# A change to a kernel

A Trainium2 kernel in raw Bass. Each change is traced through the code before it is run; then its result is given, and at the end why.

## The reference

~~~python
import numpy as np
import jax
import jax.numpy as jnp
def _softmax(x, axis=-1):
    return jax.nn.softmax(x, axis=axis)
def _gelu(x):
    return jax.nn.gelu(x, approximate=True)
def _silu(x):
    return jax.nn.silu(x)
def _sigmoid(x):
    return jax.nn.sigmoid(x)
def _layernorm(x, axis=-1, eps=1e-05):
    m = jnp.mean(x, axis=axis, keepdims=True)
    v = jnp.var(x, axis=axis, keepdims=True)
    return (x - m) / jnp.sqrt(v + eps)
def _scatter_add(tgt, idx, src, axis=0):
    return tgt.at[idx].add(src)
def _segment_sum(src, seg, n):
    return jax.ops.segment_sum(src, seg, n)
kernel_name = 'mk_adj_preln_d1_adj_r2_455312'
def setup_inputs(seed: int=0):
    np.random.seed(seed)
    _w = jnp.asarray
    def _rec_inputs():
        import jax
        import jax.numpy as jnp
        _gk = jax.random.key(seed)
        x = -0.0005207 + 1.001 * jax.random.normal(jax.random.fold_in(_gk, 1), (8192, 128), jnp.float32)
        _a = jax.random.bernoulli(jax.random.fold_in(_gk, 2), 0.000976562, (8192, 8192))
        _a = jnp.logical_or(_a, jnp.eye(8192, dtype=bool))
        _af = _a.astype(jnp.float32)
        _af = _af * jax.random.uniform(jax.random.fold_in(_gk, 3), (8192, 8192), jnp.float32, 0.05, 1)
        adj = _af
        return (x, adj)
    x, adj = _rec_inputs()
    def _L0_gnn_setup():
        import jax, jax.numpy as jnp
        import numpy as np
        ALPHA = 0.1
        N, F = (8192, 128)
        key = jax.random.key(seed)
        k1, k2, k3 = jax.random.split(key, 3)
        x = jax.random.normal(k1, (N, F), dtype=jnp.float32)
        adj = jax.random.uniform(k2, (N, N), dtype=jnp.float32)
        h = jax.random.normal(k3, (N, F), dtype=jnp.float32)
        return {'x': x, 'adj': adj, 'h': h}
    _L0_gnn_all = _L0_gnn_setup()
    _L0_gnn_in = {k: v for k, v in _L0_gnn_all.items() if k in ('h',)}
    del _L0_gnn_all
    return {'x': x, 'adj': adj, 'L0_gnn_h': _L0_gnn_in['h']}
def reference(x, adj, L0_gnn_h):
    import jax
    import jax.numpy as jnp
    def _L0_gnn_ref(x, adj, h):
        import jax, jax.numpy as jnp
        import numpy as np
        ALPHA = 0.1
        N, F = (8192, 128)
        return (1.0 - ALPHA) * (adj @ x) + ALPHA * h
    h = jnp.maximum(_layernorm(x, axis=-1), 0.0)
    x = x + _L0_gnn_ref(h, adj, L0_gnn_h)
    return x
_drawn_inputs = setup_inputs
def setup_inputs(seed=0):
    import zlib
    import numpy as np
    out = dict(_drawn_inputs(seed))
    spreads = {}
    factors = {}
    for name, (base, spread) in spreads.items():
        noise = np.random.default_rng([zlib.crc32(name.encode()), seed]).standard_normal(out[name].shape)
        drawn = base * np.exp(spread * noise) if base else spread * noise
        out[name] = jnp.asarray(drawn.astype(out[name].dtype))
    for name, factor in factors.items():
        out[name] = (out[name] * factor).astype(out[name].dtype)
    return out
~~~

## The kernel

This version passes the check below.

~~~python
import concourse.bass as bass
from concourse import mybir
from contextlib import ExitStack
def gnn_layer_kernel(nc: bass.Bass, x: bass.AP, adj: bass.AP, L0_gnn_h: bass.AP, out: bass.AP):
    fp32 = mybir.dt.float32
    fp32r = mybir.dt.float32r
    ALU = mybir.AluOpType
    ACT = mybir.ActivationFunctionType
    ALPHA, EPS = 0.1, 1e-5
    P, QUAD = 128, 32
    N, F = x.shape
    NQ = P // QUAD
    CHUNK = 512
    CHUNKS = N // CHUNK
    BLOCKS = CHUNK // QUAD
    T = 2
    W = 512
    WINDOWS = N // NQ // W
    PAIRS = W // QUAD // 2
    CPAIRS = WINDOWS * PAIRS
    S = CHUNK // P
    LOADED = 16 * NQ
    ADJ_RING = 3
    PLAIN_RING = 2
    RAW_RING = 6
    HIGH_RING = 4
    ACC_RING = 4
    LOW_LAG = 3
    VECTOR_LAG = 2
    PIECE = [range(0, 2), range(2, 4), range(4, 8)]
    KINDS = ("PGGDGPGG" "PGGDGPGG" "PGGDGPDG" "PGGDGPGG")
    SPLIT_K = [k for k in range(CPAIRS) if KINDS[k] != "P"]
    PLAIN_K = [k for k in range(CPAIRS) if KINDS[k] == "P"]
    assert KINDS[-1] == "G" and len(KINDS) == CPAIRS
    WINDOW = [(0, 0), (1, 0), (2, 0), (3, 0), (0, 1), (1, 1), (2, 1), (0, 2),
              (1, 2), (2, 2), (0, 3), (3, 1), (3, 2), (1, 3), (4, 0), (4, 1),
              (2, 3), (4, 2), (5, 0), (3, 3), (5, 1), (5, 2), (4, 3), (6, 0),
              (6, 1), (5, 3), (6, 2), (7, 0), (6, 3), (7, 1), (7, 2), (7, 3)]
    WINDOW += [(u, w) for u in range(8, CHUNKS) for w in range(WINDOWS)]
    LAST = len(WINDOW) - 1
    ORDER = [(v, g) for v in range(len(WINDOW)) for g in range(PAIRS)]
    CHUNK_OF = [WINDOW[v][0] for v, _ in ORDER]
    K_OF = [WINDOW[v][1] * PAIRS + g for v, g in ORDER]
    PLACES = len(ORDER)
    LAST_KINDS = "PDGGDPGD"
    KIND = [KINDS[k] if v < LAST else LAST_KINDS[g] for (v, g), k in zip(ORDER, K_OF)]
    SPLITS = [s for s in range(PLACES) if KIND[s] != "P"]
    PLAINS = [s for s in range(PLACES) if KIND[s] == "P"]
    POOLS = [s for s in range(PLACES) if KIND[s] == "G"]
    VECTORS = [s for s in range(PLACES) if KIND[s] == "D"]
    NTH_SPLIT = {s: i for i, s in enumerate(SPLITS)}
    NTH_PLAIN = {s: i for i, s in enumerate(PLAINS)}
    NTH_POOL = {s: i for i, s in enumerate(POOLS)}
    NTH_VECTOR = {s: i for i, s in enumerate(VECTORS)}
    FIRST = {u: min(s for s in range(PLACES) if CHUNK_OF[s] == u) for u in range(CHUNKS)}
    END = {u: max(s for s in range(PLACES) if CHUNK_OF[s] == u) for u in range(CHUNKS)}
    GROUP = [range(0, 4), range(4, 8), range(8, 16), range(16, 24), range(24, 32)]
    MOMENTS_AT = [None, 1, 9, 26, 48]
    H_AT = [0, 4, 22, 41, 63]
    H_STEP = [1, 1, 2, 2, 2]
    GROUPS = len(GROUP)
    GROUP_OF = {k: lg for lg in range(GROUPS) for k in GROUP[lg]}
    MOST = 2 * max(len(group) for group in GROUP)
    MOMENTS_PLACE = {k: MOMENTS_AT[lg] + (lg > 1) * (k - GROUP[lg][0]) for k, lg in GROUP_OF.items() if lg > 0}
    ROOT_PLACE = [None] + [MOMENTS_PLACE[GROUP[lg][-1]] + 1 for lg in range(1, GROUPS)]
    SCALE_PLACE = [None] + [ROOT_PLACE[lg] + (lg > 1) for lg in range(1, GROUPS)]
    H_PLACE = {k: H_AT[lg] + H_STEP[lg] * (k - GROUP[lg][0]) for k, lg in GROUP_OF.items()}
    X_AFTER_WINDOW = {1: 2, 3: 3, 5: 4}
    ISSUE_AT = [1, 4]
    X_ISSUE_AT = [6, 7]
    TOGETHER_FROM = 14
    COPY_AFTER, BACK_AFTER, SUM_AFTER, WRITE_AFTER, STORE_AFTER = 5, 7, 11, 13, 14
    RESIDUAL_PLACE = [END[0] - WINDOWS * PAIRS] + [END[u] + STORE_AFTER for u in range(CHUNKS - 1)]
    adj_v = adj.rearrange("(u j r) (w q c) -> u q w r j c", j=BLOCKS, r=QUAD, q=NQ, w=WINDOWS)
    x_k = x.rearrange("(w q g c t) f -> q w c g t f", w=WINDOWS, q=NQ, c=QUAD, t=T)
    x_m = x.rearrange("(u p s) f -> u p s f", p=P, s=S)
    h_m = L0_gnn_h.rearrange("(u p s) f -> u p s f", p=P, s=S)
    out_m = out.rearrange("(u p s) f -> u p s f", p=P, s=S)
    ctx = ExitStack()
    with ctx:
        def sb(name, shape, dt=fp32):
            return ctx.enter_context(nc.sbuf_tensor(name, shape, dt))
        def ps(name, shape):
            return ctx.enter_context(nc.psum_tensor(name, shape, fp32))
        def sem(name):
            return ctx.enter_context(nc.semaphore(name))
        adj_sb = sb("adj_sb", [P, ADJ_RING, BLOCKS, W])
        plain_t = sb("plain_t", [P, PLAIN_RING, 2, CHUNK])
        raw_at = -(-nc.sbuf_base // 32) * 32
        raw_t = sb("raw_t", [P, RAW_RING, 2, CHUNK])
        a_lo = nc.alloc_sbuf_tensor_at("a_lo", [P, RAW_RING, 2, CHUNK], fp32r, offset=raw_at)
        a_hi = sb("a_hi", [P, HIGH_RING, 2, CHUNK], fp32r)
        h_at = -(-nc.sbuf_base // 32) * 32
        h_plain = sb("h_plain", [P, CPAIRS, 2, F])
        h_hi = nc.alloc_sbuf_tensor_at("h_hi", [P, CPAIRS, 2, F], fp32r, offset=h_at)
        h_lo = sb("h_lo", [P, len(SPLIT_K), 2, F], fp32r)
        acc_sb = sb("acc_sb", [P, CHUNK])
        x_res = sb("x_res", [P, CHUNK])
        h_res = sb("h_res", [P, CHUNK])
        ident = sb("ident", [P, P])
        eps = sb("eps", [P, 1])
        first_root = sb("first_root", [P, 1])
        moments = sb("moments", [P, 2, MOST, 3])
        root = sb("root", [P, 2, MOST])
        recip = sb("recip", [P, 2, MOST])
        var_eps = sb("var_eps", [P, MOST])
        minus_mean = sb("minus_mean", [P, MOST])
        newton = sb("newton", [P, MOST])
        rstd = sb("rstd", [P, 2, MOST])
        shift = sb("shift", [P, 2, MOST])
        acc = ps("acc", [P, ACC_RING, CHUNK])
        turned = ps("turned", [P, 2, CHUNK])
        back = ps("back", [P, 2, CHUNK])
        out_sb = acc_sb
        first_piece_loaded = [sem(f"first_piece_loaded{b}") for b in range(len(PIECE))]
        window_loaded = [sem(f"window_loaded{w}") for w in range(ADJ_RING)]
        x_loaded = [sem(f"x_loaded{lg}") for lg in range(GROUPS)]
        const_ready = sem("const_ready")
        ident_ready = sem("ident_ready")
        moments_ready = sem("moments_ready")
        root_ready = sem("root_ready")
        recip_ready = sem("recip_ready")
        scale_step = sem("scale_step")
        scales_ready = sem("scales_ready")
        h_ready = sem("h_ready")
        h_hi_ready = sem("h_hi_ready")
        h_lo_ready = sem("h_lo_ready")
        pair_turned = sem("pair_turned")
        a_hi_ready = sem("a_hi_ready")
        low_by_pool = sem("low_by_pool")
        low_by_vector = sem("low_by_vector")
        pair_fed = sem("pair_fed")
        low_used = sem("low_used")
        acc_copied = sem("acc_copied")
        turned_back = sem("turned_back")
        res_loaded = sem("res_loaded")
        res_summed = sem("res_summed")
        out_ready = sem("out_ready")
        out_stored = sem("out_stored")
        block = ctx.enter_context(nc.Block())
        def load_window(eng, quadrants, v):
            u, w = WINDOW[v]
            for q in quadrants:
                eng.dma_start(adj_sb[q * QUAD:(q + 1) * QUAD, v % ADJ_RING, :, :],
                              adj_v[u, q, w]).then_inc(window_loaded[v % ADJ_RING], 16)
        def load_first_piece(eng, quadrants, b):
            a, e = 2 * QUAD * PIECE[b][0], 2 * QUAD * (PIECE[b][-1] + 1)
            for q in quadrants:
                eng.dma_start(adj_sb[q * QUAD:(q + 1) * QUAD, 0, :, a:e],
                              adj_v[0, q, 0, :, :, a:e]).then_inc(first_piece_loaded[b], 16)
        def load_x(eng, quadrants, lg):
            a, b = GROUP[lg][0], GROUP[lg][-1] + 1
            for q in quadrants:
                eng.dma_start(h_plain[q * QUAD:(q + 1) * QUAD, a:b, :, :].rearrange("p (g k) t f -> p g (k t f)", k=T // 2),
                              x_k[q, a // PAIRS, :, a % PAIRS:a % PAIRS + b - a].rearrange("c g t f -> c g (t f)")).then_inc(x_loaded[lg], 16)
        def wait_window_free(eng, v):
            eng.wait_ge(pair_turned, (v - ADJ_RING + 1) * PAIRS)
        def wait_low(eng, s):
            if KIND[s] == "D":
                eng.wait_ge(low_by_vector, NTH_VECTOR[s] + 1)
            else:
                eng.wait_ge(low_by_pool, NTH_POOL[s] + 1)
        def tiles_of(lg):
            return 2 * len(GROUP[lg])
        def store(eng, quadrants, u):
            rows = slice(quadrants[0] * QUAD, (quadrants[-1] + 1) * QUAD)
            eng.wait_ge(out_ready, u + 1)
            eng.dma_start(out_m[u, rows], out_sb[rows, :].rearrange("p (s f) -> p s f", f=F)).then_inc(out_stored, 16)
        def load_residual(eng, quadrants, u, to, of):
            rows = slice(quadrants[0] * QUAD, (quadrants[-1] + 1) * QUAD)
            if u > 0:
                eng.wait_ge(out_ready, u)
            eng.dma_start(to[rows, :].rearrange("p (s f) -> p s f", f=F), of[u, rows]).then_inc(res_loaded, 16)
        @block.sync
        def _(sp):
            half = (0, 1)
            load_x(sp, half, 0)
            load_first_piece(sp, half, 0)
            load_x(sp, half, 1)
            load_first_piece(sp, half, 1)
            load_first_piece(sp, half, 2)
            load_window(sp, half, 1)
            load_x(sp, half, X_AFTER_WINDOW[1])
            load_window(sp, half, 2)
            for s in range(PLACES + STORE_AFTER + 1):
                for v in range(ADJ_RING, len(WINDOW)):
                    if s == (v - ADJ_RING + 1) * PAIRS:
                        wait_window_free(sp, v)
                        load_window(sp, half, v)
                        if v in X_AFTER_WINDOW:
                            load_x(sp, half, X_AFTER_WINDOW[v])
                for u in range(CHUNKS):
                    if s == END[u] + STORE_AFTER:
                        store(sp, half, u)
                    if s == RESIDUAL_PLACE[u]:
                        load_residual(sp, half, u, x_res, x_m)
                        load_residual(sp, half, u, h_res, h_m)
            sp.wait_ge(out_stored, 32 * CHUNKS)
        @block.gpsimd
        def _(pool):
            steps = [0]
            def step(ins):
                steps[0] += 1
                ins.then_inc(scale_step, 1)
                pool.wait_ge(scale_step, steps[0])
            def layernorm_scales(lg):
                i, n = lg % 2, tiles_of(lg)
                if lg > 0:
                    pool.wait_ge(scales_ready, lg)
                pool.wait_ge(moments_ready, GROUP[lg][-1] + 1)
                nc.gpsimd.tensor_scalar(var_eps[:, :n], moments[:, i, :n, 2], 1.0 / F, EPS, ALU.mult, ALU.add)
                step(nc.gpsimd.tensor_scalar(minus_mean[:, :n], moments[:, i, :n, 1], -1.0, 0.0, ALU.mult, ALU.add))
                pool.wait_ge(recip_ready, lg + 1)
                step(nc.gpsimd.tensor_tensor(newton[:, :n], recip[:, i, :n], recip[:, i, :n], ALU.mult))
                step(nc.gpsimd.tensor_tensor(newton[:, :n], newton[:, :n], var_eps[:, :n], ALU.mult))
                step(nc.gpsimd.tensor_scalar(newton[:, :n], newton[:, :n], -0.5, 1.5, ALU.mult, ALU.add))
                if lg >= 2:
                    pool.wait_ge(h_ready, 2 * (GROUP[lg - 2][-1] + 1))
                step(nc.gpsimd.tensor_tensor(rstd[:, i, :n], recip[:, i, :n], newton[:, :n], ALU.mult))
                nc.gpsimd.tensor_tensor(shift[:, i, :n], minus_mean[:, :n], rstd[:, i, :n],
                                        ALU.mult).then_inc(scales_ready, 1)
            def low_part(s):
                i = NTH_SPLIT[s]
                pool.wait_ge(a_hi_ready, i + 1)
                nc.gpsimd.tensor_tensor(a_lo[:, i % RAW_RING, :, :], raw_t[:, i % RAW_RING, :, :],
                                        a_hi[:, i % HIGH_RING, :, :].bitcast(fp32),
                                        ALU.subtract).then_inc(low_by_pool, 1)
            nc.gpsimd.memset(eps[:, :], EPS).then_inc(const_ready, 1)
            nc.gpsimd.memset(ident[:, :], 0.0).then_inc(const_ready, 1)
            pool.wait_ge(const_ready, 2)
            nc.gpsimd.affine_select(out=ident[:, :], in_=ident[:, :], compare_op=ALU.not_equal, fill=1.0,
                                    base=0, pattern=[[-1, P]], channel_multiplier=1).then_inc(ident_ready, 1)
            layernorm_scales(0)
            for s in range(PLACES):
                for lg in range(1, GROUPS):
                    if s == SCALE_PLACE[lg]:
                        layernorm_scales(lg)
                if KIND[s] == "G":
                    low_part(s)
        @block.scalar
        def _(act):
            def take_root(lg):
                if lg == 0:
                    act.wait_ge(const_ready, 2)
                act.wait_ge(moments_ready, GROUP[lg][-1] + 1)
                nc.scalar.activation(root[:, lg % 2, :tiles_of(lg)], moments[:, lg % 2, :tiles_of(lg), 2], ACT.Sqrt,
                                     bias=eps[:, :], scale=1.0 / F).then_inc(root_ready, 1)
            def make_h(k):
                lg = GROUP_OF[k]
                act.wait_ge(scales_ready, lg + 1)
                if KINDS[k] == "P":
                    to = h_plain[:, k, :, :]
                else:
                    n = SPLIT_K.index(k)
                    to = back[:, n % 2, 0:2 * F].rearrange("p (t f) -> p t f", f=F)
                    if n >= 2:
                        act.wait_ge(h_lo_ready, n - 1)
                for i in range(2):
                    t = 2 * (k - GROUP[lg][0]) + i
                    nc.scalar.activation(to[:, i, :], h_plain[:, k, i, :], ACT.Relu, bias=shift[:, lg % 2, t:t + 1],
                                         scale=rstd[:, lg % 2, t:t + 1]).then_inc(h_ready, 1)
                if KINDS[k] != "P":
                    act.wait_ge(h_ready, 2 * k + 2)
                    nc.scalar.copy(h_hi[:, k, :, :], to).then_inc(h_hi_ready, 1)
            def high_part(s):
                i = NTH_SPLIT[s]
                act.wait_ge(pair_turned, s + 1)
                if i >= HIGH_RING:
                    before = SPLITS[i - HIGH_RING]
                    act.wait_ge(pair_fed, before + 1)
                    wait_low(act, before)
                raw = turned[:, :, :] if KIND[s] == "D" else raw_t[:, i % RAW_RING, :, :]
                nc.scalar.copy(a_hi[:, i % HIGH_RING, :, :], raw).then_inc(a_hi_ready, 1)
            def copy_acc(u):
                act.wait_ge(low_used, NTH_SPLIT[END[u]] + 1)
                if u > 0:
                    act.wait_ge(out_stored, 32 * u)
                nc.scalar.copy(acc_sb[:, :], acc[:, u % ACC_RING, :]).then_inc(acc_copied, 1)
            half = (2, 3)
            load_x(act, half, 0)
            load_first_piece(act, half, 0)
            act.wait_ge(const_ready, 1)
            nc.scalar.activation(first_root[:, :], eps[:, :], ACT.Sqrt)
            load_x(act, half, 1)
            load_first_piece(act, half, 1)
            take_root(0)
            for s in range(PLACES + STORE_AFTER + 1):
                for i in range(2):
                    if s == 0:
                        load_first_piece(act, half[i:i + 1], 2)
                    if s == 2 + i:
                        load_window(act, half[i:i + 1], 1)
                    if s == 4 + i:
                        load_x(act, half[i:i + 1], X_AFTER_WINDOW[1])
                    if s == 6 + i:
                        load_window(act, half[i:i + 1], 2)
                    for v in range(ADJ_RING, len(WINDOW)):
                        if s == (v - ADJ_RING + 1) * PAIRS + (ISSUE_AT[i] if v < TOGETHER_FROM else 0):
                            wait_window_free(act, v)
                            load_window(act, half[i:i + 1], v)
                        if v in X_AFTER_WINDOW and s == (v - ADJ_RING + 1) * PAIRS + X_ISSUE_AT[i]:
                            load_x(act, half[i:i + 1], X_AFTER_WINDOW[v])
                for lg in range(1, GROUPS):
                    if s == ROOT_PLACE[lg]:
                        take_root(lg)
                for k in range(CPAIRS):
                    if s == H_PLACE[k]:
                        make_h(k)
                if s in NTH_SPLIT:
                    high_part(s)
                for u in range(CHUNKS):
                    if s == END[u] + COPY_AFTER:
                        copy_acc(u)
                    if s == END[u] + STORE_AFTER:
                        store(act, half, u)
                    if s == RESIDUAL_PLACE[u] + 1:
                        load_residual(act, half, u, x_res, x_m)
                    if s == RESIDUAL_PLACE[u] + 2:
                        load_residual(act, half, u, h_res, h_m)
        @block.vector
        def _(dve):
            def moments_of_pair(k):
                lg = GROUP_OF[k]
                t = 2 * (k - GROUP[lg][0])
                dve.wait_ge(x_loaded[lg], LOADED)
                if k == GROUP[lg][0] and lg >= 2:
                    dve.wait_ge(scales_ready, lg - 1)
                nc.vector.bn_stats(moments[:, lg % 2, t:t + 2, :].rearrange("p t m -> p (t m)"),
                                   h_plain[:, k, :, :].rearrange("p t f -> p f t")).then_inc(moments_ready, 1)
            def layernorm_recip(lg):
                dve.wait_ge(root_ready, lg + 1)
                nc.vector.reciprocal(recip[:, lg % 2, :tiles_of(lg)],
                                     root[:, lg % 2, :tiles_of(lg)]).then_inc(recip_ready, 1)
            def low_part_of_h(k):
                n = SPLIT_K.index(k)
                dve.wait_ge(h_hi_ready, n + 1)
                made = back[:, n % 2, 0:2 * F].rearrange("p (t f) -> p t f", f=F)
                nc.vector.tensor_tensor(h_lo[:, n, :, :], made, h_hi[:, k, :, :].bitcast(fp32),
                                        ALU.subtract).then_inc(h_lo_ready, 1)
            def scales_and_low_h(s):
                for lg in range(1, GROUPS):
                    if s == SCALE_PLACE[lg]:
                        layernorm_recip(lg)
                for k in SPLIT_K:
                    if s == H_PLACE[k] + 2:
                        low_part_of_h(k)
            def turn_pair(s):
                v, g = ORDER[s]
                if v == 0:
                    for b in range(len(PIECE)):
                        if g == PIECE[b][0]:
                            dve.wait_ge(first_piece_loaded[b], LOADED)
                elif g == 0:
                    loads = v // ADJ_RING + (v % ADJ_RING > 0)
                    dve.wait_ge(window_loaded[v % ADJ_RING], loads * LOADED)
                group = 2 * g // T
                blocks = adj_sb[:, v % ADJ_RING, :, group * T * QUAD:(group + 1) * T * QUAD]
                blocks = blocks.rearrange("p j (c t) -> p t j c", t=T)[:, 2 * g % T:2 * g % T + 2]
                if KIND[s] == "P":
                    i = NTH_PLAIN[s]
                    to = plain_t[:, i % PLAIN_RING, :, :]
                    if i >= PLAIN_RING:
                        dve.wait_ge(pair_fed, PLAINS[i - PLAIN_RING] + 1)
                elif KIND[s] == "G":
                    i = NTH_SPLIT[s]
                    to = raw_t[:, i % RAW_RING, :, :]
                    if i >= RAW_RING:
                        dve.wait_ge(low_used, i - RAW_RING + 1)
                else:
                    i = NTH_VECTOR[s]
                    to = turned[:, :, :]
                    if i > 0:
                        dve.wait_ge(low_by_vector, i)
                nc.vector.transpose(to.rearrange("p t (j r) -> p t j r", r=QUAD),
                                    blocks).then_inc(pair_turned, 1)
            def low_part(s):
                i = NTH_SPLIT[s]
                dve.wait_ge(a_hi_ready, i + 1)
                if i >= RAW_RING:
                    dve.wait_ge(low_used, i - RAW_RING + 1)
                nc.vector.tensor_tensor(a_lo[:, i % RAW_RING, :, :], turned[:, :, :],
                                        a_hi[:, i % HIGH_RING, :, :].bitcast(fp32),
                                        ALU.subtract).then_inc(low_by_vector, 1)
            def sum_last_residual(u):
                dve.wait_ge(res_loaded, 64 * (u + 1))
                nc.vector.scalar_tensor_tensor(out=x_res[:, :], in0=h_res[:, :], scalar=ALPHA, in1=x_res[:, :],
                                               op0=ALU.mult, op1=ALU.add).then_inc(res_summed, 1)
            def write_last_out(u):
                dve.wait_ge(res_summed, u + 1)
                dve.wait_ge(turned_back, u + 1)
                nc.vector.scalar_tensor_tensor(out=out_sb[:, :], in0=back[:, u % 2, :], scalar=1.0 - ALPHA,
                                               in1=x_res[:, :], op0=ALU.mult, op1=ALU.add).then_inc(out_ready, 1)
            def add_residual(u):
                dve.wait_ge(res_loaded, 64 * (u + 1))
                dve.wait_ge(turned_back, u + 1)
                nc.vector.scalar_tensor_tensor(out=back[:, u % 2, :], in0=back[:, u % 2, :], scalar=1.0 - ALPHA,
                                               in1=x_res[:, :], op0=ALU.mult, op1=ALU.add).then_inc(res_summed, 1)
            def write_out(u):
                dve.wait_ge(res_summed, u + 1)
                nc.vector.scalar_tensor_tensor(out=out_sb[:, :], in0=h_res[:, :], scalar=ALPHA, in1=back[:, u % 2, :],
                                               op0=ALU.mult, op1=ALU.add).then_inc(out_ready, 1)
            for k in GROUP[0]:
                moments_of_pair(k)
            layernorm_recip(0)
            for s in range(PLACES + WRITE_AFTER + 1):
                early = s < PAIRS
                if early:
                    scales_and_low_h(s)
                if s < PLACES:
                    turn_pair(s)
                if s >= VECTOR_LAG and s - VECTOR_LAG in NTH_VECTOR:
                    low_part(s - VECTOR_LAG)
                for k in MOMENTS_PLACE:
                    if s == MOMENTS_PLACE[k]:
                        moments_of_pair(k)
                if not early:
                    scales_and_low_h(s)
                for u in range(CHUNKS):
                    if s == END[u] + SUM_AFTER:
                        add_residual(u) if u < CHUNKS - 1 else sum_last_residual(u)
                    if s == END[u] + WRITE_AFTER:
                        write_out(u) if u < CHUNKS - 1 else write_last_out(u)
        @block.tensor
        def _(pe):
            def feed(s):
                u, k = CHUNK_OF[s], K_OF[s]
                if u >= ACC_RING and k == 0:
                    pe.wait_ge(acc_copied, u - ACC_RING + 1)
                if KIND[s] == "P":
                    pe.wait_ge(pair_turned, s + 1)
                    if u == 0:
                        pe.wait_ge(h_ready, 2 * k + 2)
                    slot = NTH_PLAIN[s] % PLAIN_RING
                    for i in range(2):
                        last = nc.tensor.matmul(acc[:, u % ACC_RING, :], h_plain[:, k, i, :],
                                                plain_t[:, slot, i, :], start=(k == 0 and i == 0), stop=False)
                else:
                    n = SPLIT_K.index(k)
                    slot = NTH_SPLIT[s] % HIGH_RING
                    pe.wait_ge(a_hi_ready, NTH_SPLIT[s] + 1)
                    if u == 0:
                        pe.wait_ge(h_hi_ready, n + 1)
                    for i in range(2):
                        nc.tensor.matmul(acc[:, u % ACC_RING, :], h_hi[:, k, i, :], a_hi[:, slot, i, :],
                                         start=(k == 0 and i == 0), stop=False)
                    if u == 0:
                        pe.wait_ge(h_lo_ready, n + 1)
                    for i in range(2):
                        last = nc.tensor.matmul(acc[:, u % ACC_RING, :], h_lo[:, n, i, :], a_hi[:, slot, i, :],
                                                start=False, stop=False)
                last.then_inc(pair_fed, 1)
            def feed_low(s):
                u, k = CHUNK_OF[s], K_OF[s]
                wait_low(pe, s)
                slot = NTH_SPLIT[s] % RAW_RING
                for i in range(2):
                    last = nc.tensor.matmul(acc[:, u % ACC_RING, :], h_hi[:, k, i, :], a_lo[:, slot, i, :],
                                            start=False, stop=(s == END[u] and i == 1))
                last.then_inc(low_used, 1)
            def turn_back(u):
                pe.wait_ge(acc_copied, u + 1)
                if u == 0:
                    pe.wait_ge(ident_ready, 1)
                if u >= 2:
                    pe.wait_ge(out_ready, u - 1)
                columns = acc_sb[:, :].rearrange("f (p s) -> f s p", s=S)
                for i in range(S):
                    last = nc.tensor.transpose(back[:, u % 2, i * F:(i + 1) * F], columns[:, i, :], ident[:, :])
                last.then_inc(turned_back, 1)
            for s in range(PLACES + BACK_AFTER + 1):
                if s < PLACES:
                    feed(s)
                if s >= LOW_LAG and s - LOW_LAG in NTH_SPLIT:
                    feed_low(s - LOW_LAG)
                for u in range(CHUNKS):
                    if s == END[u] + BACK_AFTER:
                        turn_back(u)
_INS = ['x', 'adj', 'L0_gnn_h']
_OUTS = [((8192, 128), 'float32')]
def kernel(**inputs):
    import numpy as _np
    import concourse.bacc as _bacc
    from concourse import mybir as _mybir
    from concourse.bass_utils import run_bass_kernel_spmd as _run
    nc = _bacc.Bacc("TRN2", target_bir_lowering=False, num_devices=1)
    arrays, args = {}, []
    for name in _INS:
        a = _np.ascontiguousarray(inputs[name])
        arrays[f"in_{name}_dram"] = a
        args.append(nc.dram_tensor(f"in_{name}_dram", a.shape, _mybir.dt.from_np(a.dtype), kind="ExternalInput").ap())
    for i, (shape, dtype) in enumerate(_OUTS):
        dt = _mybir.dt.from_np(_np.dtype(dtype))
        args.append(nc.dram_tensor(f"out_{i}_dram", shape, dt, kind="ExternalOutput").ap())
    gnn_layer_kernel(nc, *args)
    r = _run(nc, [arrays], core_ids=[0])
    got = tuple(r.results[0][f"out_{i}_dram"] for i in range(len(_OUTS)))
    return got[0]
~~~

## The check

Each version is built for the chip and then run in the instruction-level simulator with its race detector on. The run must end, and the outputs must be finite and agree with the reference within bounds. A version can fail by a data race, a semaphore race, a deadlock, NaN or inf, wrong values, a read of memory that it has not written, or a refusal by the build. The simulator fills memory that was never written with NaN and refuses most reads of bytes that still belong to an earlier tile.

## Change 1, to the kernel above

~~~diff
--- before.py
+++ after.py
@@ -1,6 +1,7 @@
 import concourse.bass as bass
 from concourse import mybir
 from contextlib import ExitStack
+import math
 def gnn_layer_kernel(nc: bass.Bass, x: bass.AP, adj: bass.AP, L0_gnn_h: bass.AP, out: bass.AP):
     fp32 = mybir.dt.float32
     fp32r = mybir.dt.float32r
@@ -28,7 +29,7 @@
     LOW_LAG = 3
     VECTOR_LAG = 2
     PIECE = [range(0, 2), range(2, 4), range(4, 8)]
-    KINDS = ("PGGDGPGG" "PGGDGPGG" "PGGDGPDG" "PGGDGPGG")
+    KINDS = ("PGGPGGDG" "PGDGGGDG" "PGDGPGDG" "PGGPGGDG")
     SPLIT_K = [k for k in range(CPAIRS) if KINDS[k] != "P"]
     PLAIN_K = [k for k in range(CPAIRS) if KINDS[k] == "P"]
     assert KINDS[-1] == "G" and len(KINDS) == CPAIRS
@@ -42,7 +43,7 @@
     CHUNK_OF = [WINDOW[v][0] for v, _ in ORDER]
     K_OF = [WINDOW[v][1] * PAIRS + g for v, g in ORDER]
     PLACES = len(ORDER)
-    LAST_KINDS = "PDGGDPGD"
+    LAST_KINDS = "PDGPDGGD"
     KIND = [KINDS[k] if v < LAST else LAST_KINDS[g] for (v, g), k in zip(ORDER, K_OF)]
     SPLITS = [s for s in range(PLACES) if KIND[s] != "P"]
     PLAINS = [s for s in range(PLACES) if KIND[s] == "P"]
@@ -59,6 +60,8 @@
     H_AT = [0, 4, 22, 41, 63]
     H_STEP = [1, 1, 2, 2, 2]
     GROUPS = len(GROUP)
+    VECTOR_LOW_AT = {min(s + VECTOR_LAG, s // PAIRS * PAIRS + PAIRS - 1 if s // PAIRS < LAST else PLACES + 1): s for s in VECTORS}
+    assert len(VECTOR_LOW_AT) == len(VECTORS)
     GROUP_OF = {k: lg for lg in range(GROUPS) for k in GROUP[lg]}
     MOST = 2 * max(len(group) for group in GROUP)
     MOMENTS_PLACE = {k: MOMENTS_AT[lg] + (lg > 1) * (k - GROUP[lg][0]) for k, lg in GROUP_OF.items() if lg > 0}
@@ -94,20 +97,26 @@
         h_plain = sb("h_plain", [P, CPAIRS, 2, F])
         h_hi = nc.alloc_sbuf_tensor_at("h_hi", [P, CPAIRS, 2, F], fp32r, offset=h_at)
         h_lo = sb("h_lo", [P, len(SPLIT_K), 2, F], fp32r)
+        acc_at = -(-nc.sbuf_base // 32) * 32
         acc_sb = sb("acc_sb", [P, CHUNK])
         x_res = sb("x_res", [P, CHUNK])
         h_res = sb("h_res", [P, CHUNK])
         ident = sb("ident", [P, P])
         eps = sb("eps", [P, 1])
         first_root = sb("first_root", [P, 1])
-        moments = sb("moments", [P, 2, MOST, 3])
-        root = sb("root", [P, 2, MOST])
-        recip = sb("recip", [P, 2, MOST])
-        var_eps = sb("var_eps", [P, MOST])
-        minus_mean = sb("minus_mean", [P, MOST])
-        newton = sb("newton", [P, MOST])
-        rstd = sb("rstd", [P, 2, MOST])
-        shift = sb("shift", [P, 2, MOST])
+        scratch_at = [acc_at]
+        def scratch(name, shape):
+            size = 4 * math.prod(shape[1:])
+            scratch_at[0] += size
+            return nc.alloc_sbuf_tensor_at(name, shape, fp32, offset=scratch_at[0] - size)
+        moments = scratch("moments", [P, 2, MOST, 3])
+        root = scratch("root", [P, 2, MOST])
+        recip = scratch("recip", [P, 2, MOST])
+        var_eps = scratch("var_eps", [P, MOST])
+        minus_mean = scratch("minus_mean", [P, MOST])
+        newton = scratch("newton", [P, MOST])
+        rstd = scratch("rstd", [P, 2, MOST])
+        shift = scratch("shift", [P, 2, MOST])
         acc = ps("acc", [P, ACC_RING, CHUNK])
         turned = ps("turned", [P, 2, CHUNK])
         back = ps("back", [P, 2, CHUNK])
@@ -408,8 +417,8 @@
                     scales_and_low_h(s)
                 if s < PLACES:
                     turn_pair(s)
-                if s >= VECTOR_LAG and s - VECTOR_LAG in NTH_VECTOR:
-                    low_part(s - VECTOR_LAG)
+                if s in VECTOR_LOW_AT:
+                    low_part(VECTOR_LOW_AT[s])
                 for k in MOMENTS_PLACE:
                     if s == MOMENTS_PLACE[k]:
                         moments_of_pair(k)
~~~

### Trace

1. The diff, in order.
- `import math` only.
- `KINDS`: which pairs are P, G or D. It touches `h_lo` size, `SPLIT_K`, all `NTH_*` tables, `plain_t`, `raw_t`/`a_lo`, `a_hi`, `turned`, `back` slots, and every count on `a_hi_ready`, `low_used`, `low_by_*`.
- `LAST_KINDS`: the same for the last window.
- `VECTOR_LOW_AT`: the place at which Vector makes the low part, with an assert.
- `acc_at` and `scratch`: eight statistics tensors move onto `acc_sb`.
- Vector loop: `low_part` is called through the map.

2. Kinds. P is now k = 0, 3, 8, 16, 20, 24, 27, seven in place of eight, so `len(SPLIT_K)` is 25. The string has 32 letters and ends in G, so the assert holds. Could the last window ask for a plain operand where only `h_hi` exists? Row 3 is "PGGPGGDG" and `LAST_KINDS` is "PDGPDGGD": P at g 0 and 3 in both. `h_plain` for k 24 and 27 stays plain, and the other k find themselves in `SPLIT_K`. Closed.

3. Space, per partition. `adj_sb` 98304, `plain_t` 8192, `raw_t` 24576, `a_hi` 16384, `h_plain` 32768: 180224. `h_lo` 25*1024 = 25600: 205824. Three [P, 512] tensors 6144, `ident` 512, two small ones at most 64: 212544. The usable size of about 208 KiB is 212992. The old total was 204800 + 6144 + 512 + 64 + 1088 = 212608, so the new one is 64 bytes smaller. It fits.

4. Scratch extents. MOST = 16. moments 384, root 128, recip 128, var_eps 64, minus_mean 64, newton 64, rstd 128, shift 128: 1088 bytes, under the 2048 of `acc_sb`, and all offsets are multiples of 32. None reaches `x_res`, which is loaded from place 55 on (`END[0] - 32`, END[0] = 87), while statistics are still live. The tensors do not overlap one another because `scratch_at[0]` advances by each size.

5. Does the first write of `acc_sb` come while statistics are still live? Its first writer is `copy_acc(0)` on Scalar at place 92, which waits `low_used >= NTH_SPLIT[87] + 1`. Last uses are those of group 4. Vector's `bn_stats` writes moments, then `moments_ready` 32 is waited on by Scalar (`take_root(4)`) and Pool. Scalar's read of moments and write of root raise `root_ready` 5, waited on by Vector's reciprocal. Its read of root and write of recip raise `recip_ready` 5, waited on by Pool. Pool's var_eps, minus_mean and newton work is chained by `step`, and the last operation, which reads minus_mean and rstd, raises `scales_ready` to 5. Scalar waits for 5 in `make_h(24)`.

6. Remaining readers are Scalar's own activations over rstd and shift, ending with `make_h(31)` at place 77. k = 31 is split, so `act.wait_ge(h_ready, 64)` follows and covers their completion, k = 27's included. So every access to scratch has completed before place 92 on the queue that writes `acc_sb`. Later writers of the bytes (`write_out`, `copy_acc(u)`) come after this. No statistic is used after group 4. Closed by the `h_ready` wait.

7. Does the reverse direction matter, a scratch tensor read before being written under its own name? Each keeps its old first writer: moments by `bn_stats`, root by Sqrt, recip by reciprocal, the rest by Pool. `acc_sb` is written whole before `turn_back` reads it.

8. `VECTOR_LOW_AT`. For D at g = 6 the key is g = 7 (min of s + 2 and the window end). For D at g = 2 it is g = 4. The last window has D at 1, 4, 7 with keys 3, 6, 9, since the cap there is PLACES + 1. Keys 4 and 7 in one window are distinct, so the assert holds. PLACES + 1 lies within the loop of PLACES + 14 trips. Keys rise with s, so `low_by_vector` keeps its order.

9. Can Vector block itself on `turned`? `turn_pair` of the i-th D waits `low_by_vector >= i`. D at 2, low at 4, next D at 6: met. D at 6, low at 7, next D at 9 or later: met. Last window: 1 then 3, 4 then 6, 7: met. Scalar's read of `turned` is finished too, since `low_part` waited `a_hi_ready`. That wait also orders the transposed data before the same-engine read.

10. First trips. Splits are s = 1, 2, 4, 5, 6, 7 (i 0..5). Vector at s = 7 runs `low_part(6)`, needing `a_hi_ready` 5. Scalar at place 6: `make_h(6)` has n = 4 and needs `h_lo_ready` 3, which is k = 4's low, made by Vector at s = 6 before its turn. `high_part(6)` then needs `pair_turned` 7 and, for before = 1, `pair_fed` 2 and Pool's first low part. `feed(1)` needs `h_lo_ready` 1, made at Vector s = 3. All are earlier, so no cycle.

11. s = 8: plain index 2 waits `pair_fed` 1. s = 9: i = 6 waits `low_used` 1, TensorE place 4, whose `feed(4)` needs k = 4's `h_lo`, made at s = 6. s = 10: `low_used` 2, place 5, needs k = 5's low, made at s = 7. s = 12: i = 8 waits `low_used` 3, place 7; `feed(7)` needs k = 7's low, made at Vector s = 9. s = 15: i = 11 waits `low_used` 6, which is s = 7 at place 10: reached. `low_part(14)` needs before = 9 fed and lowered by Pool: done.

12. A middle trip, window (0, 1), places 32..39, "PGDGGGDG". The run of five splits from 33 on is longer than before. D at 38 has low at 39; its `high_part` needs the split four back (34, a D), whose low was at 36. Ring waits on `low_used` look at least six splits back, and the TensorE lag of 3 keeps that at or before s - 3. `h_lo` for k = 15 is made at 38, before feed 39.

13. Statistics steps meet the shifted low parts. Pool blocks at places 18, 35, 57 for `recip_ready`, supplied at the end of the same Vector step. At 35 Vector has no low part (34 is lowered at 36), at 57 none, at 18 none. Turns there wait only on lows six or more splits back, already issued by Pool or Vector. No cycle.

14. Plain ring of 2. Plains i - 2 and i are at least five places apart (0, 3, 8, 11), so `pair_fed` is met by an earlier feed. The data hazard on `plain_t` is held by that wait.

15. `raw_t`/`a_lo` slots: both G turns and D low parts wait `low_used >= i - 5`. `a_hi` slots: `pair_fed` and `wait_low`. Slots of `back` for h: `h_lo_ready >= n - 1`. TensorE's first write to `back`, `turn_back(0)` at 94, follows its wait for `h_lo_ready` 25 in `feed(87)`, so the bank of every made h is free. `stop` and `copy_acc` at the end: END of chunk 15 is D, with low at END + 2, `feed_low` at END + 3 and the copy at END + 5.

16. Accuracy: one fewer k goes plain and one more goes three-term split, the same arithmetic as the other split k. Nothing is dropped: each split pair still gets h_hi*a_hi, h_lo*a_hi and h_hi*a_lo.

17. Weighing. The riskiest new access is Scalar's copy into `acc_sb` over the statistics, closed by `act.wait_ge(h_ready, 2 * k + 2)` together with the `scales_ready` chain. Second is the earlier Vector low part, traced without a cycle. The forecast is a pass, with residual risk in slot timing not traced place by place.

Verdict before the run: it passes the check (chance of passing: 91 in 100).

### Result

The version passed the check.

## Why change 1 passed

A near version was refused by the build:

~~~text
AssertionError: ran out of SBUF while allocating tensor moments (dt.float32[128, 2, 16, 3]); need 384B, have 316B (base=229028, top=229344)
  line 496, in kernel: gnn_layer_kernel(nc, *args)
  line 105, in gnn_layer_kernel: moments = sb("moments", [P, 2, MOST, 3])
  line 84, in sb: return ctx.enter_context(nc.sbuf_tensor(name, shape, dt))
~~~

From that version to this one:

~~~diff
--- before.py
+++ after.py
@@ -2,4 +2,5 @@
 from concourse import mybir
 from contextlib import ExitStack
+import math
 def gnn_layer_kernel(nc: bass.Bass, x: bass.AP, adj: bass.AP, L0_gnn_h: bass.AP, out: bass.AP):
     fp32 = mybir.dt.float32
@@ -29,5 +30,5 @@
     VECTOR_LAG = 2
     PIECE = [range(0, 2), range(2, 4), range(4, 8)]
-    KINDS = ("PGGPGGDG" "PGGPGGDG" "PGDGPGDG" "PGDGGGDG")
+    KINDS = ("PGGPGGDG" "PGDGGGDG" "PGDGPGDG" "PGGPGGDG")
     SPLIT_K = [k for k in range(CPAIRS) if KINDS[k] != "P"]
     PLAIN_K = [k for k in range(CPAIRS) if KINDS[k] == "P"]
@@ -43,5 +44,5 @@
     K_OF = [WINDOW[v][1] * PAIRS + g for v, g in ORDER]
     PLACES = len(ORDER)
-    LAST_KINDS = "PDGGDPGD"
+    LAST_KINDS = "PDGPDGGD"
     KIND = [KINDS[k] if v < LAST else LAST_KINDS[g] for (v, g), k in zip(ORDER, K_OF)]
     SPLITS = [s for s in range(PLACES) if KIND[s] != "P"]
@@ -97,4 +98,5 @@
         h_hi = nc.alloc_sbuf_tensor_at("h_hi", [P, CPAIRS, 2, F], fp32r, offset=h_at)
         h_lo = sb("h_lo", [P, len(SPLIT_K), 2, F], fp32r)
+        acc_at = -(-nc.sbuf_base // 32) * 32
         acc_sb = sb("acc_sb", [P, CHUNK])
         x_res = sb("x_res", [P, CHUNK])
@@ -103,12 +105,17 @@
         eps = sb("eps", [P, 1])
         first_root = sb("first_root", [P, 1])
-        moments = sb("moments", [P, 2, MOST, 3])
-        root = sb("root", [P, 2, MOST])
-        recip = sb("recip", [P, 2, MOST])
-        var_eps = sb("var_eps", [P, MOST])
-        minus_mean = sb("minus_mean", [P, MOST])
-        newton = sb("newton", [P, MOST])
-        rstd = sb("rstd", [P, 2, MOST])
-        shift = sb("shift", [P, 2, MOST])
+        scratch_at = [acc_at]
+        def scratch(name, shape):
+            size = 4 * math.prod(shape[1:])
+            scratch_at[0] += size
+            return nc.alloc_sbuf_tensor_at(name, shape, fp32, offset=scratch_at[0] - size)
+        moments = scratch("moments", [P, 2, MOST, 3])
+        root = scratch("root", [P, 2, MOST])
+        recip = scratch("recip", [P, 2, MOST])
+        var_eps = scratch("var_eps", [P, MOST])
+        minus_mean = scratch("minus_mean", [P, MOST])
+        newton = scratch("newton", [P, MOST])
+        rstd = scratch("rstd", [P, 2, MOST])
+        shift = scratch("shift", [P, 2, MOST])
         acc = ps("acc", [P, ACC_RING, CHUNK])
         turned = ps("turned", [P, 2, CHUNK])
~~~

The deciding rule comes from the message: the allocator had `base=229028, top=229344`, so 316 bytes, when `moments` asked for 384. Both versions have seven P pairs, so `h_lo` holds 25 pairs, 25600 bytes, 1024 more than in the kernel before the change. The near version puts all eight statistics tensors, 1088 bytes, after `first_root`. This one gives them fixed offsets from `acc_at`, inside the 2048 bytes of `acc_sb`, and allocates nothing more in SBUF.

That aliasing is where it could most easily break. The first writer of `acc_sb` is `copy_acc(0)` on Scalar at place 92 (`END[0]` = 87, plus 5). The last readers of the statistics are the Relu activations over `rstd` and `shift`, ending with `make_h(31)` at place 77. Since `KINDS[31]` is G, `act.wait_ge(h_ready, 2 * k + 2)` waits for 64 there, the count of all activations, on the queue that later copies. Work on the other statistics is ordered before them through `moments_ready`, `root_ready`, `recip_ready`, `scale_step` and `scales_ready`. `assert KINDS[-1] == "G"` keeps that final wait in place.

The trace in hindsight. The forecast was right. Steps 5 and 6 decided it: they follow the statistics to the `h_ready` wait for 64 before place 92.

Step 3 is false in "212992": the message leaves 316 bytes after the 4 bytes of `first_root`, which is 288 after `first_root` padded to 32, so on the trace's own padded sum of 212544 the limit is 212832. The conclusion that it fits stands.

Step 12 is false in "run of five splits from 33 on": in "PGDGGGDG" places 33 to 39 are all splits, seven. Its ring and lag checks still hold.

The pass settles the space, in the build, and, in the simulator, the reuse of `acc_sb` and the early `low_part` at key 7. Nothing here shows a chip run.

To carry over. When short-lived tensors are placed by fixed offset over a later buffer to save SBUF, sum their bytes against that buffer, and find the waits or explicit drains that, directly or through other engines' waits, order the later writer after every last access to the old data.
